# A change to a kernel

A Trainium2 kernel in Tile. Each change is traced through the code before it is run; then its result is given, and at the end why.

## The inputs

From the reference program:

~~~python
kernel_name = 'mk_xattn_ffn_d2_seqx_r4_9ff374'
~~~

The reference program's inputs, by name, type and shape:

~~~text
x: float32 [2, 512, 1024]
ctx_4096: float32 [2, 1024, 1024]
mask_BxSxS2_ff0: float32 [2, 512, 1024]
L0_xattn_x1_scale: float32 [1]
L0_xattn_x1_zp: float32 [1]
L0_xattn_x2_scale: float32 [1]
L0_xattn_x2_zp: float32 [1]
L0_ffn_W: float32 [1024, 1024]
L0_ffn_b: float32 [1024]
L0_ffn_A: float32 [8, 16, 1024]
L0_ffn_B: float32 [8, 1024, 16]
L0_ffn_router_W: float32 [8, 1024]
L0_ffn_router_b: float32 [8]
L1_xattn_wq: float32 [1024, 4096]
L1_xattn_wk: float32 [1024, 1024]
L1_xattn_wv: float32 [1024, 1024]
L1_xattn_wo: float32 [4096, 1024]
L1_ffn_W_up: float32 [1024, 1024]
L1_ffn_gate_w: float32 [4, 1024]
L1_ffn_expert_bias: float32 [4]
L1_ffn_lora_A: float32 [4, 8, 1024]
L1_ffn_lora_B: float32 [4, 1024, 8]
~~~

## The kernel

This version passes the check below.

~~~python
from contextlib import ExitStack
from itertools import chain
import numpy as np
import concourse.bass as bass
import concourse.tile as tile
from concourse import mybir
from concourse._compat import with_exitstack
from concourse.bass import ts
from concourse.masks import make_identity
F32 = mybir.dt.float32
BF16 = mybir.dt.bfloat16
AF = mybir.ActivationFunctionType
ALU = mybir.AluOpType
AX = mybir.AxisListType
P = 128
B, S, D = 2, 512, 1024
S2 = 1024
NH, NKV, DH = 32, 8, 128
GRP = NH // NKV
E0, R0 = 8, 16
E1, R1 = 4, 8
Q_START, Q_END = 179, S - 1
LORA_SCALING = 2.0
EPS = 1e-5
QMAX = 255.0
RND = 12582912.0
QMID = 128.0
NT = S // P
NC = D // P
NKT = S2 // P
HALF = 512
ATT_SCALE = float(np.float32(1.0) / np.sqrt(np.float32(DH)))
@with_exitstack
def decoder_kernel(
    ctx: ExitStack,
    tc: tile.TileContext,
    x_in: bass.AP,
    ctx_in: bass.AP,
    ctxT_in: bass.AP,
    maskT_in: bass.AP,
    qparams: dict,
    w0T: bass.AP,
    b0: bass.AP,
    a0T: bass.AP,
    bl0T: bass.AP,
    r0T: bass.AP,
    rb0: bass.AP,
    wq: bass.AP,
    wk: bass.AP,
    wv: bass.AP,
    wo: bass.AP,
    wupT: bass.AP,
    gaT: bass.AP,
    ebias: bass.AP,
    bl1T: bass.AP,
    cos_in: bass.AP,
    sin_in: bass.AP,
    out: bass.AP,
):
    nc = tc.nc
    const = ctx.enter_context(tc.tile_pool(name="const", bufs=1))
    sb = ctx.enter_context(tc.tile_pool(name="sb", bufs=1))
    ps = ctx.enter_context(tc.tile_pool(name="ps", bufs=2, space=bass.MemoryType.PSUM))
    dr = ctx.enter_context(tc.tile_pool(name="dr", bufs=1, space=bass.MemoryType.DRAM))
    n_tiles = [0]
    def new(shape, tag, bufs, dtype=F32):
        n_tiles[0] += 1
        return sb.tile(list(shape), dtype, tag=tag, name=f"{tag}_{n_tiles[0]}", bufs=bufs)
    def u8(shape, dtype=F32):
        return new(shape, "u8", 14, dtype)
    def u4(shape, dtype=F32):
        return new(shape, "u4", 17, dtype)
    def u2(shape, dtype=F32):
        return new(shape, "u2", 10, dtype)
    def small(shape):
        return new(shape, "small", 16)
    def ps_wide():
        n_tiles[0] += 1
        return ps.tile([P, D], F32, tag="wide", name=f"wide_{n_tiles[0]}", bufs=2)
    def ps_b(shape=(P, HALF), dtype=F32):
        n_tiles[0] += 1
        return ps.tile(list(shape), dtype, tag="b", name=f"b_{n_tiles[0]}", bufs=4)
    def ps_tr():
        return ps_b((P, 4, P))
    def spill(shape, name):
        return dr.tile(list(shape), F32, tag=name, name=name, bufs=1)
    ident = const.tile([P, P], F32, name="ident")
    make_identity(nc, ident)
    eps_t = const.tile([P, 1], F32, name="eps_t")
    nc.gpsimd.memset(eps_t, EPS)
    prefer = const.tile([P, E1], F32, name="prefer")
    for e in range(E1):
        nc.gpsimd.memset(prefer[:, e : e + 1], float(E1 - e))
    sel = const.tile([P, E0], F32, name="sel")
    nc.vector.tensor_reduce(sel, ident.rearrange("p (e r) -> p e r", r=R0), AX.X, ALU.add)
    qp = {}
    for name, ap in qparams.items():
        t = const.tile([P, 1], F32, name=f"qp_{name}")
        nc.gpsimd.dma_start(t, ap.partition_broadcast(P))
        qp[name] = t
    for side in ("x1", "x2"):
        t = const.tile([P, 1], F32, name=f"qp_inv_{side}")
        nc.vector.reciprocal(t, qp[f"{side}_scale"])
        qp[f"{side}_inv"] = t
    c_x1 = const.tile([P, 1], F32, name="c_x1")
    c_x2 = const.tile([P, 1], F32, name="c_x2")
    for c_t, side in ((c_x1, "x1"), (c_x2, "x2")):
        nc.vector.tensor_scalar(c_t, qp[f"{side}_zp"], -1.0, QMID, ALU.mult, ALU.add)
    kc2 = const.tile([P, 1], F32, name="kc2")
    nc.vector.tensor_scalar_mul(kc2, c_x2, float(D))
    s12 = const.tile([P, 1], F32, name="s12")
    nc.vector.tensor_tensor(s12, qp["x1_scale"], qp["x2_scale"], ALU.mult)
    ident_b = const.tile([P, P], BF16, name="ident_b")
    nc.vector.tensor_copy(ident_b, ident)
    ones_b = const.tile([P, P], BF16, name="ones_b")
    nc.vector.memset(ones_b, 1.0)
    rb_t = const.tile([P, E0], F32, name="rb_t")
    nc.gpsimd.dma_start(rb_t, rb0.partition_broadcast(P))
    eb_t = const.tile([P, E1], F32, name="eb_t")
    nc.gpsimd.dma_start(eb_t, ebias.partition_broadcast(P))
    r0_t = const.tile([P, NC, E0], F32, name="r0_t")
    nc.gpsimd.dma_start(r0_t, r0T.rearrange("(c p) e -> p c e", p=P))
    NGA = E1 + E1 * R1
    ga_t = const.tile([P, NC, NGA], F32, name="ga_t")
    nc.gpsimd.dma_start(ga_t, gaT.rearrange("(c p) e -> p c e", p=P))
    cos_t = [const.tile([P, HALF], F32, name="cos_t"), None]
    sin_t = [const.tile([P, HALF], F32, name="sin_t"), None]
    evac = [0]
    def copy_out(dst, src):
        evac[0] += 1
        if evac[0] % 2:
            nc.scalar.copy(dst, src)
        else:
            nc.vector.tensor_copy(dst, src)
    def moments(x_t, mv):
        stats = small([P, 2, 6])
        for i in range(2):
            nc.vector.bn_stats(stats[:, i, :], x_t[:, ts(i, HALF)])
        nc.vector.bn_aggr(mv, stats)
    def scaled(x_t, mean, rstd):
        h = u4([P, D])
        nc.vector.tensor_scalar(h, x_t, mean, rstd, ALU.subtract, ALU.mult)
        return h
    def layernorm(x_t):
        mv = small([P, 2])
        moments(x_t, mv)
        rstd = small([P, 1])
        nc.scalar.activation(rstd, mv[:, 1:2], AF.Sqrt, bias=eps_t)
        nc.vector.reciprocal(rstd, rstd)
        return scaled(x_t, mv[:, 0:1], rstd)
    def all_moments(b):
        mv, ready = small([P, NT, 2]), []
        for t in range(NT):
            moments(rows(b, t), mv[:, t, :])
            yield ready
        rstd = small([P, NT])
        nc.scalar.activation(rstd, mv[:, :, 1], AF.Sqrt, bias=eps_t)
        yield ready
        nc.vector.reciprocal(rstd, rstd)
        ready += [(mv[:, t, 0:1], rstd[:, t : t + 1]) for t in range(NT)]
        yield ready
    def quantized(dst, src, side):
        nc.vector.tensor_scalar(
            src, src, qp[f"{side}_inv"], qp[f"{side}_zp"], ALU.mult, ALU.add
        )
        nc.vector.tensor_scalar(src, src, 0.0, QMAX, ALU.max, ALU.min)
        nc.vector.tensor_scalar(dst, src, RND, RND + QMID, ALU.add, ALU.subtract)
    def transposed(src, dsts):
        tr = ps_wide().rearrange("p (i n) -> p i n", n=P)
        for i in range(NC):
            nc.tensor.transpose(tr[:, i, :], src[:, ts(i, P)], ident)
        nc.scalar.copy(dsts[0], tr[:, 0:4, :])
        nc.vector.tensor_copy(dsts[1], tr[:, 4:8, :])
    def rope(dst, acc, half, scale):
        for _ in rope_steps(dst, acc, half, scale):
            pass
    def rope_steps(dst, acc, half, scale):
        rot = u2([P, HALF])
        nc.scalar.activation(rot[0:64, :], acc[64:128, :], AF.Copy, scale=scale)
        nc.scalar.activation(rot[64:128, :], acc[0:64, :], AF.Copy, scale=scale)
        yield
        nc.vector.scalar_tensor_tensor(
            dst, acc, scale, cos_t[half], ALU.mult, ALU.mult
        )
        nc.vector.tensor_tensor(rot, rot, sin_t[half], ALU.mult)
        nc.vector.tensor_tensor(dst, dst, rot, ALU.add)
    def left_sums(eng, *args):
        return last_of(left_steps(eng, *args))
    def right_sums(eng, *args):
        return last_of(right_steps(eng, *args))
    def last_of(steps):
        for result in steps:
            pass
        return result
    def left_steps(eng, a11, a12, a21, a22, fresh):
        s1 = fresh()
        eng.tensor_tensor(s1, a21, a22, ALU.add)
        yield
        s2 = fresh()
        eng.tensor_tensor(s2, s1, a11, ALU.subtract)
        yield
        eng.tensor_tensor(a21, a11, a21, ALU.subtract)
        yield
        s4 = fresh()
        eng.tensor_tensor(s4, a12, s2, ALU.subtract)
        yield [a11, a12, s4, a22, s1, s2, a21]
    def right_steps(eng, b11, b12, b21, b22, fresh):
        t1 = fresh()
        eng.tensor_tensor(t1, b12, b11, ALU.subtract)
        yield
        t2 = fresh()
        eng.tensor_tensor(t2, b22, t1, ALU.subtract)
        yield
        eng.tensor_tensor(b12, b22, b12, ALU.subtract)
        yield
        t4 = fresh()
        eng.tensor_tensor(t4, b21, t2, ALU.subtract)
        yield [b11, b21, b22, t4, t1, t2, b12]
    def seven(product, emit):
        banks = {}
        for i in (1, 2, 6, 7, 5, 4, 3):
            first = {2: 1, 4: 7, 3: 5}.get(i, i)
            if i == first:
                banks[i] = ps_b()
            acc = banks[first]
            product(i, acc, i == first)
            if i == 1:
                u, c22, c21 = u2([P, HALF]), None, None
                nc.scalar.copy(u, acc)
            elif i == 2:
                emit(0, 0, acc)
            elif i == 6:
                nc.vector.tensor_tensor(u, u, acc, ALU.add)
            elif i == 7:
                c22 = u2([P, HALF])
                nc.vector.tensor_tensor(c22, u, acc, ALU.add)
            elif i == 5:
                nc.vector.tensor_tensor(c22, c22, acc, ALU.add)
                emit(1, 1, c22)
            elif i == 4:
                c21 = u2([P, HALF])
                nc.vector.tensor_tensor(c21, u, acc, ALU.add)
                emit(1, 0, c21)
            else:
                nc.vector.tensor_tensor(u, u, acc, ALU.add)
                emit(0, 1, u)
            yield
    def seven_onto(product, place, order=(1, 6, 2, 7, 5, 4, 3)):
        banks = {}
        for i in order:
            first = {2: 1, 4: 7, 3: 5}.get(i, i)
            if i == first:
                banks[i] = ps_b()
            acc = banks[first]
            product(i, acc, i == first)
            if i == 1:
                u = u2([P, HALF])
                nc.scalar.copy(u, acc)
            elif i == 6:
                nc.vector.tensor_tensor(u, u, acc, ALU.add)
            else:
                c = place(*{2: (0, 0), 7: (1, 1), 5: (1, 1), 4: (1, 0), 3: (0, 1)}[i])
                nc.vector.tensor_tensor(c, c, acc, ALU.add)
                if i != 2 and i != 7:
                    nc.gpsimd.tensor_tensor(c, c, u, ALU.add)
            yield
    def pair(a, b):
        for _ in range(2):
            next(a)
            yield
            next(b)
            yield
        yield from a
        yield from b
    def weave(main, side, every, skip=0):
        for i, _ in enumerate(main):
            if i >= skip and (i - skip) % every == 0:
                next(side, None)
    def advance(stretches, n):
        for _ in range(n):
            next(stretches)
    def accumulate(acc, pairs, start):
        for k, (lhsT, rhs) in enumerate(pairs):
            nc.tensor.matmul(
                acc,
                lhsT,
                rhs,
                start=start and k == 0,
                stop=k == len(pairs) - 1,
                skip_group_check=True,
            )
    def quad_weights(dram, q):
        raw = []
        for mh in range(2):
            for ch in range(2):
                w = u4([P, 4, 256])
                nc.sync.dma_start(w, dram[q, mh, ch])
                raw.append(w)
        return quad_sums(raw)
    def quad_sums(raw):
        return left_sums(nc.vector, *raw, lambda: u4([P, 4, 256]))
    x = [None] * B
    def rows(b, t):
        return x[b][t // 2][:, t % 2, :]
    def halves():
        return [u8([P, 2, D]) for _ in range(2)]
    kT_d = [[spill([P, S2], f"kT{b}_{g}") for g in range(NKV)] for b in range(B)]
    v_d = [[spill([P, NKT, 256], f"v{b}_{g}") for g in range(NKV // 2)] for b in range(B)]
    x_d = [[spill([P, 2, D], f"x{b}_{i}") for i in range(2)] for b in range(B)]
    q_d = [[spill([P, S], f"q{b}_{hd}") for hd in range(NH)] for b in range(B)]
    wo_d = [{i: spill([P, 2, HALF], f"wo{g}_{i}") for i in (4, 5, 6, 7)} for g in range(NKV)]
    def context_quarter(b, ch, kh, queue):
        t = u8([P, 4, HALF])
        queue.dma_start(
            t,
            ctxT_in[b, ts(ch, 4 * P), ts(kh, HALF)].rearrange("(c p) n -> p c n", p=P),
        )
        return t
    def context_sums(quarters):
        return right_sums(nc.vector, *quarters, lambda: u8([P, 4, HALF]))
    def quantized_product(b):
        x[b] = halves()
        for t in range(NT):
            nc.sync.dma_start(rows(b, t), x_in[b, ts(t, P), :])
        q2 = [u8([P, 4, D], BF16) for _ in range(2)]
        for k in range(NKT):
            c_t = u4([P, D])
            nc.sync.dma_start(c_t, ctx_in[b, ts(k, P), :])
            quantized(q2[k // 4][:, k % 4, :], c_t, "x2")
            if k % 2:
                yield
        x1T = u8([P, NC, S], BF16)
        rsum, l1s = [], []
        def turned(t):
            tr = ps_wide().bitcast(BF16)[:, 0 : NC * P].rearrange("p (c n) -> p c n", c=NC)
            for c in range(NC):
                nc.tensor.transpose(tr[:, c, :], l1s[t][:, ts(c, P)], ident_b)
            copy_out(x1T[:, :, ts(t, P)], tr)
        for t in range(NT):
            h = layernorm(rows(b, t))
            l1 = u2([P, D], BF16)
            quantized(l1, h, "x1")
            r = small([P, 1])
            nc.scalar.activation(h, l1, AF.Copy, accum_out=r)
            nc.vector.tensor_scalar(r, r, c_x2, None, ALU.mult)
            rsum.append(r)
            l1s.append(l1)
            if t > 1:
                turned(t - 2)
            yield
        turned(NT - 2)
        yield
        turned(NT - 1)
        cs = ps_wide()
        for n in range(2):
            for k in range(NKT):
                nc.tensor.matmul(
                    cs[:, ts(n, HALF)],
                    ones_b,
                    q2[k // 4][:, k % 4, ts(n, HALF)],
                    start=(k == 0),
                    stop=(k == NKT - 1),
                )
        csum = u4([P, D])
        nc.vector.tensor_scalar(csum, cs, kc2, c_x1, ALU.add, ALU.mult)
        yield
        for t in range(NT):
            acc = ps_wide()
            for n in range(2):
                for c in range(NC):
                    nc.tensor.matmul(
                        acc[:, ts(n, HALF)],
                        x1T[:, c, ts(t, P)],
                        q2[c // 4][:, c % 4, ts(n, HALF)],
                        start=(c == 0),
                        stop=(c == NC - 1),
                    )
            y = u4([P, D])
            nc.vector.scalar_tensor_tensor(y, acc, rsum[t], csum, ALU.add, ALU.add)
            xs = rows(b, t)
            nc.vector.scalar_tensor_tensor(xs, y, s12, xs, ALU.mult, ALU.add)
            yield
    def keys(b, q, ctx_ops, w):
        def group(m):
            def product(i, acc, start):
                accumulate(
                    acc,
                    [(w[i - 1][:, c, ts(m, P)], ctx_ops[i - 1][:, c, :]) for c in range(4)],
                    start,
                )
            def emit(i, j, src):
                dst = u2([P, HALF]) if (i, j) == (0, 0) else src
                rope(dst, src, j, 1.0)
                nc.sync.dma_start(kT_d[b][4 * q + 2 * i + m][:, ts(j, HALF)], dst)
            return seven(product, emit)
        return group(0), group(1)
    def values(b, q, ctx_ops, w):
        def blocks(kp):
            def product(i, acc, start):
                for n in range(2):
                    accumulate(
                        acc[:, ts(n, 256)],
                        [
                            (ctx_ops[i - 1][:, c, ts(2 * kp + n, P)], w[i - 1][:, c, :])
                            for c in range(4)
                        ],
                        start and n == 0,
                    )
            def emit(i, j, src):
                if (i, j) == (0, 0):
                    dst = u2([P, HALF])
                    nc.scalar.copy(dst, src)
                    src = dst
                nc.sync.dma_start(
                    v_d[b][2 * q + i][:, 4 * j + 2 * kp : 4 * j + 2 * kp + 2, :],
                    src.rearrange("p (k n) -> p k n", k=2),
                )
            return seven(product, emit)
        return blocks(0), blocks(1)
    def transposed_norm(b, places, ready=None):
        h = None
        for t in range(NT + 1):
            ahead = None
            if t < NT:
                ahead = scaled(rows(b, t), *ready[t]) if ready else layernorm(rows(b, t))
            if t:
                transposed(h, [places[j][t - 1] for j in range(2)])
            h = ahead
            yield
    def normed(b, tile, n, ready=None):
        if n == 2:
            hs = [tile([P, 4, S]) for _ in range(2)]
            quarters = [[hs[ch][:, :, ts(th, 256)] for ch in range(2)] for th in range(2)]
        else:
            quarters = [[tile([P, 4, 256]) for _ in range(2)] for _ in range(2)]
        steps = transposed_norm(
            b,
            [[quarters[t // 2][j][:, :, ts(t % 2, P)] for t in range(NT)] for j in range(2)],
            ready,
        )
        return quarters, steps
    def token_sums(quarters, fresh):
        return left_sums(
            nc.vector, quarters[0][0], quarters[0][1], quarters[1][0], quarters[1][1], fresh
        )
    def chunk(quarters, c, t):
        return quarters[t // 2][c // 4][:, c % 4, ts(t % 2, P)]
    def matrix(dram, tile, n):
        parts = []
        for i in range(4 // n):
            quarters = []
            for ch in range(2):
                for nh in range(2):
                    t = tile([P, n, HALF])
                    nc.sync.dma_start(
                        t,
                        dram[4 * P * ch + n * P * i : 4 * P * ch + n * P * (i + 1), ts(nh, HALF)].rearrange(
                            "(c p) n -> p c n", p=P
                        ),
                    )
                    quarters.append(t)
            parts.append(right_sums(nc.vector, *quarters, lambda: tile([P, n, HALF])))
        return lambda i, c: parts[c // n][i - 1][:, c % n, :]
    def linear(b, h_ops, w_ops, tT, bl):
        def blocks(s):
            lora = {2: (0, 0), 4: (1, 0), 5: (1, 1), 3: (2, 1)}
            def product(i, acc, start):
                pairs = [
                    (h_ops[i - 1][:, c, ts(s, P)], w_ops(i, c))
                    for c in range(4)
                ]
                if i in lora:
                    th, nh = lora[i]
                    pairs.append((tT()[th][:, ts(s, P)], bl[:, ts(nh, HALF)]))
                accumulate(acc, pairs, start)
            return seven_onto(
                product,
                lambda i, j: rows(b, 2 * i + s)[:, ts(j, HALF)],
                (1, 2, 6, 7, 5, 4, 3),
            )
        return pair(blocks(0), blocks(1))
    def split_tokens(tT, diff):
        nc.vector.tensor_tensor(diff, tT[:, 0:256], tT[:, 256:S], ALU.subtract)
        return tT[:, 0:256], tT[:, 256:S], diff
    def routed(b, quarters, a_t, b_t, result):
        for t in range(NT):
            nc.gpsimd.tensor_tensor(rows(b, t), rows(b, t), b_t, ALU.add)
        qm = small([P, 2, NC])
        for j in range(2):
            cs = slice(4 * j, 4 * j + 4)
            nc.vector.tensor_reduce(
                qm[:, 0, cs], quarters[0][j][:, :, Q_START:], AX.X, ALU.add
            )
            nc.vector.tensor_reduce(
                qm[:, 1, cs], quarters[1][j][:, :, : Q_END - 256], AX.X, ALU.add
            )
        nc.vector.tensor_tensor(qm[:, 0, :], qm[:, 0, :], qm[:, 1, :], ALU.add)
        nc.vector.tensor_scalar_mul(qm[:, 0, :], qm[:, 0, :], 1.0 / (Q_END - Q_START))
        yield
        yield
        racc = ps_b()
        for c in range(NC):
            nc.tensor.matmul(
                racc[:, :E0],
                qm[:, 0, c : c + 1].to_broadcast([P, P]),
                r0_t[:, c, :],
                start=(c == 0),
                stop=(c == NC - 1),
            )
        lg = small([P, E0])
        nc.vector.tensor_tensor(lg, racc[:, :E0], rb_t, ALU.add)
        nmx = small([P, 1])
        nc.vector.tensor_reduce(nmx, lg, AX.X, ALU.max, negate=True)
        ssum = small([P, 1])
        nc.scalar.activation(lg, lg, AF.Exp, bias=nmx, accum_out=ssum)
        nc.vector.reciprocal(ssum, ssum)
        nc.vector.tensor_tensor(lg, lg, sel, ALU.mult)
        rt = small([P, 1])
        nc.vector.tensor_reduce(rt, lg, AX.X, ALU.add)
        nc.vector.tensor_scalar(rt, rt, ssum, LORA_SCALING, ALU.mult, ALU.mult)
        yield
        yield
        yield
        tacc = ps_b()
        for th in range(2):
            for c in range(NC):
                nc.tensor.matmul(
                    tacc[:, ts(th, 256)],
                    a_t[:, c, :],
                    quarters[th][c // 4][:, c % 4, :],
                    start=(c == 0),
                    stop=(c == NC - 1),
                )
        tT, diff = u2([P, S]), u2([P, 256])
        nc.vector.tensor_scalar(tT, tacc, rt, None, ALU.mult)
        result[b] = split_tokens(tT, diff)
        yield
    def queries(q, h_ops, w, later=None):
        def head(m):
            def product(i, acc, start):
                accumulate(
                    acc,
                    [(w[i - 1][:, c, ts(m, P)], h_ops[i - 1][:, c, :]) for c in range(4)],
                    start,
                )
            def finish(i, j, src):
                dst = u2([P, HALF]) if (i, j) == (0, 0) else src
                yield from rope_steps(dst, src, 0, ATT_SCALE)
                nc.sync.dma_start(q_d[j][4 * q + 2 * i + m], dst)
            def emit(i, j, src):
                steps = finish(i, j, src)
                next(steps)
                if later is None:
                    next(steps, None)
                else:
                    later.append(steps)
            return seven(product, emit)
        return head(0), head(1)
    def output_sums(g):
        raw = []
        for kh in range(2):
            t = u8([P, 2, 2, HALF])
            nc.sync.dma_start(
                t,
                wo[ts(2 * g + kh, 2 * P), :].rearrange("(i p) (j n) -> p j i n", p=P, j=2),
            )
            raw.append(t)
        sums = u8([P, 2, 2, HALF])
        places = iter([sums[:, 0], sums[:, 1], raw[1][:, 0]])
        ops = right_sums(
            nc.vector, raw[0][:, 0], raw[0][:, 1], raw[1][:, 0], raw[1][:, 1], lambda: next(places)
        )
        for i in (4, 5, 6, 7):
            nc.sync.dma_start(wo_d[g][i], ops[i - 1])
    def output_operand(g, i):
        t = u4([P, 2, HALF])
        if i < 4:
            kh, nh = {1: (0, 0), 2: (1, 0), 3: (1, 1)}[i]
            nc.sync.dma_start(
                t,
                wo[ts(2 * g + kh, 2 * P), ts(nh, HALF)].rearrange("(i p) n -> p i n", p=P),
            )
        else:
            nc.sync.dma_start(t, wo_d[g][i])
        return t
    def over_partitions(src, op, negate=False):
        src = src.rearrange("p (q t) -> p t q", t=NT)
        tr = ps_wide()[:, 0:HALF].rearrange("p (t q) -> p t q", t=NT)
        for t in range(NT):
            nc.tensor.transpose(tr[:, t, :], src[:, t, :], ident)
        r = small([P, NT])
        nc.vector.tensor_reduce(r, tr, AX.X, op, negate=negate)
        return r
    def to_row(col):
        n_tiles[0] += 1
        row = dr.tile([S], F32, tag="row", name=f"row_{n_tiles[0]}", bufs=8)
        nc.scalar.dma_start(row.rearrange("(p t) -> p t", t=NT), col)
        return row
    def from_row(row):
        t = u2([P, S])
        nc.scalar.dma_start(t, row.partition_broadcast(P))
        return t
    mask = [None] * 4
    class Head:
        def __init__(self, n, kv, oT):
            self.b, self.hd = n // NH, n % NH
            self.kT, self.v = kv
            self.oT = oT
            self.qT = u2([P, S])
            nc.sync.dma_start(self.qT, q_d[self.b][self.hd])
            self.e = []
        def scores(self, j):
            if j % 2 == 0:
                self.e.append(u8([P, 4, S]))
            sc = ps_wide()
            for n in range(2):
                nc.tensor.matmul(
                    sc[:, ts(n, HALF)],
                    self.kT[:, ts(2 * j + n, P)],
                    self.qT,
                    start=True,
                    stop=True,
                )
            if self.hd == 0:
                mask[j] = u4([P, 2, S])
                nc.sync.dma_start(
                    mask[j],
                    maskT_in[self.b, ts(j, 2 * P), :].rearrange("(k p) q -> p k q", p=P),
                )
            js = slice(2 * (j % 2), 2 * (j % 2) + 2)
            nc.vector.tensor_tensor(
                self.e[j // 2][:, js, :], sc.rearrange("p (k q) -> p k q", k=2), mask[j], ALU.add
            )
        def tree(self):
            e = self.e
            m = self.m = u4([P, 2, S])
            nc.vector.tensor_tensor(m, e[0][:, 0:2, :], e[0][:, 2:4, :], ALU.max)
            yield
            nc.vector.tensor_tensor(m, m, e[1][:, 0:2, :], ALU.max)
            yield
            nc.vector.tensor_tensor(m, m, e[1][:, 2:4, :], ALU.max)
            yield
            nc.vector.tensor_tensor(m[:, 0, :], m[:, 0, :], m[:, 1, :], ALU.max)
            yield
        def turn_maximum(self):
            self.nmx = over_partitions(self.m[:, 0, :], ALU.max, True)
            self.nmx = to_row(self.nmx)
        def turn_sum(self):
            den = over_partitions(self.d[:, 0, :], ALU.add)
            nc.vector.reciprocal(den, den)
            self.den = to_row(den)
        def place_maximum(self):
            self.nmf = ps_b()
            nc.scalar.copy(self.nmf, self.nmx)
        def exponential(self, j):
            e = self.e[j]
            nc.vector.tensor_tensor(
                e, e, self.nmf.unsqueeze(1).to_broadcast([P, 4, S]), ALU.add
            )
            nc.scalar.activation(e, e, AF.Exp)
            if j == 0:
                d = self.d = u4([P, 2, S])
                nc.gpsimd.tensor_tensor(d, e[:, 0:2, :], e[:, 2:4, :], ALU.add)
            else:
                d = self.d
                nc.gpsimd.tensor_tensor(d, d, e[:, 0:2, :], ALU.add)
                nc.gpsimd.tensor_tensor(d, d, e[:, 2:4, :], ALU.add)
                nc.gpsimd.tensor_tensor(d[:, 0, :], d[:, 0, :], d[:, 1, :], ALU.add)
        def attend(self, j):
            if j == 0:
                self.acc = ps_b()
            for k in range(4 * j, 4 * j + 4):
                nc.tensor.matmul(
                    self.acc,
                    self.v[:, k, :],
                    self.e[j][:, k % 4, :],
                    start=(k == 0),
                    stop=(k == NKT - 1),
                )
            if j:
                nc.scalar.copy(self.oT, self.acc)
        def normalize(self):
            nc.gpsimd.tensor_tensor(self.oT, self.oT, self.den, ALU.mult)
    def projection(b, o_ops, w_ops):
        for s in range(2):
            def product(i, acc, start):
                accumulate(
                    acc,
                    [(o_ops[i - 1][:, h, ts(s, P)], w_ops[i][:, h, :]) for h in range(2)],
                    start,
                )
            yield from seven_onto(product, lambda i, j: rows(b, 2 * i + s)[:, ts(j, HALF)])
    def attention(extra):
        total = B * NH
        heads, outs, kv = {}, {}, {}
        stretches = iter(())
        def begin(n):
            if n >= total:
                return
            gg = n // GRP
            if gg not in kv:
                b, g = gg // NKV, gg % NKV
                kT = u4([P, S2])
                nc.sync.dma_start(kT, kT_d[b][g])
                v = u4([P, NKT, DH])
                nc.sync.dma_start(v, v_d[b][g // 2][:, :, ts(g % 2, DH)])
                kv[gg] = kT, v
                outs[gg] = u8([P, GRP, S])
            heads[n] = Head(n, kv[gg], outs[gg][:, n % GRP, :])
        begin(0)
        for n in range(-2, total + GRP + 1):
            new, mid, old = heads.get(n + 2), heads.get(n + 1), heads.get(n)
            begin(n + 3)
            if new:
                for j in range(4):
                    new.scores(j)
            yield
            if n - 1 in heads:
                heads.pop(n - 1).normalize()
            if n == GRP - 1 or n == NH:
                x[n // NH] = halves()
                for t, d in zip(x[n // NH], x_d[n // NH]):
                    nc.sync.dma_start(t, d)
            if GRP <= n <= total and n % GRP == 0:
                oT = outs.pop(n // GRP - 1)
                sums = u8([P, 3, 2, 256])
                places = iter(range(3))
                o_ops = left_sums(
                    nc.gpsimd,
                    oT[:, 0:2, 0:256],
                    oT[:, 2:4, 0:256],
                    oT[:, 0:2, 256:S],
                    oT[:, 2:4, 256:S],
                    lambda: sums[:, next(places)],
                )
                following = n // GRP - 1, o_ops
            tree = new.tree() if new else iter(())
            k = (n - 1) % GRP
            if n > GRP and k == 0:
                gg, o_ops = following
                stretches = projection(gg // NKV, o_ops, dict(w_ops))
            for _ in range(3 + k % 2):
                next(stretches, None)
                next(tree, None)
            if n > GRP and gg + 1 < B * NKV:
                for i in {2: (1, 6, 2), 3: (7, 5, 4, 3)}.get(k, ()):
                    w_ops[i] = output_operand((gg + 1) % NKV, i)
            for _ in range(extra.pop(n, 0)):
                next(extra["products"])
                next(tree, None)
            if n == GRP:
                w_ops = {i: output_operand(0, i) for i in (1, 6, 2, 7, 5, 4, 3)}
            for steps in (tree, *extra["later"]):
                for _ in steps:
                    pass
            extra["later"].clear()
            yield
            if mid:
                mid.place_maximum()
            if old:
                old.turn_sum()
                old.attend(0)
            if mid:
                mid.exponential(0)
            if old:
                old.den = from_row(old.den)
            if new:
                new.turn_maximum()
            if mid:
                mid.exponential(1)
            if new:
                new.nmx = from_row(new.nmx)
            if old:
                old.attend(1)
            yield
    def gated(quarters):
        zT, diff = u2([P, S]), u2([P, 256])
        gaccs = []
        for t in range(NT):
            if t % 2 == 0:
                gacc2 = ps_b((P, 2, 256))
            gacc = gacc2[:, t % 2]
            for c in range(NC):
                nc.tensor.matmul(
                    gacc[:, :NGA],
                    chunk(quarters, c, t),
                    ga_t[:, c, :],
                    start=(c == 0),
                    stop=(c == NC - 1),
                )
            gaccs.append(gacc)
        zs = []
        for t, gacc in enumerate(gaccs):
            lg = small([P, E1])
            nc.vector.tensor_tensor(lg, gacc[:, :E1], eb_t, ALU.add)
            mx = small([P, 1])
            nc.vector.tensor_reduce(mx, lg, AX.X, ALU.max)
            nc.vector.tensor_scalar(lg, lg, mx, None, ALU.is_equal)
            nc.vector.tensor_tensor(lg, lg, prefer, ALU.mult)
            nc.vector.tensor_reduce(mx, lg, AX.X, ALU.max)
            nc.vector.tensor_scalar(lg, lg, mx, None, ALU.is_equal)
            if t % 2 == 0:
                z2 = u2([P, 2, P])
                nc.gpsimd.memset(z2, 0.0)
            z = z2[:, t % 2]
            nc.vector.tensor_tensor(
                z[:, : E1 * R1].rearrange("p (e r) -> p e r", r=R1),
                gacc[:, E1:NGA].rearrange("p (e r) -> p e r", r=R1),
                lg.unsqueeze(2).to_broadcast([P, E1, R1]),
                ALU.mult,
            )
            zs.append(z)
        yield
        tr = ps_tr()
        for t, z in enumerate(zs):
            nc.tensor.transpose(tr[:, t, :], z, ident)
        nc.vector.tensor_copy(zT, tr.rearrange("p t n -> p (t n)"))
        yield split_tokens(zT, diff)
    ctx.enter_context(tc.manual_schedule(engines={mybir.EngineType.PE}))
    wk_raw = [[u4([P, 4, 256]) for _ in range(4)] for _ in range(2)]
    ctx_raw = [u8([P, 4, HALF]) for _ in range(4)]
    def load_weight(q, mh, ch):
        nc.sync.dma_start(wk_raw[q][2 * mh + ch], wk[q, mh, ch])
    def load_context(queue, ch, kh, cs):
        queue.dma_start(
            ctx_raw[2 * ch + kh][:, cs, :],
            ctxT_in[0, ts(ch, 4 * P), ts(kh, HALF)].rearrange("(c p) n -> p c n", p=P)[:, cs, :],
        )
    for c in range(4):
        cs = slice(c, c + 1)
        nc.sync.dma_start(wk_raw[0][0][:, cs, :], wk[0, 0, 0][:, cs, :])
        load_context(nc.scalar, 0, 0, cs)
    load_weight(0, 0, 1)
    load_context(nc.scalar, 1, 0, slice(0, 2))
    load_context(nc.sync, 1, 0, slice(2, 4))
    load_weight(1, 0, 0)
    load_weight(1, 0, 1)
    nc.sync.dma_start(cos_t[0], cos_in[:, 0:HALF])
    nc.sync.dma_start(sin_t[0], sin_in[:, 0:HALF])
    for ch in range(2):
        load_weight(0, 1, ch)
        load_context(nc.sync, ch, 1, slice(0, 4))
    late = u4([P, 2, HALF])
    nc.sync.dma_start(late[:, 0, :], cos_in[:, HALF:S2])
    nc.sync.dma_start(late[:, 1, :], sin_in[:, HALF:S2])
    cos_t[1], sin_t[1] = late[:, 0, :], late[:, 1, :]
    for ch in range(2):
        load_weight(1, 1, ch)
    ctx_ops = [ctx_raw[0], ctx_raw[2]] + [None] * 5
    w = [wk_raw[q][0:2] + [None] * 5 for q in range(2)]
    first = [keys(0, q, ctx_ops, w[q]) for q in range(2)]
    with tc.manual_schedule(engines={mybir.EngineType.DVE}):
        rights = right_steps(nc.vector, *ctx_raw, lambda: u8([P, 4, HALF]))
        lefts = left_steps(nc.vector, *wk_raw[0], lambda: u4([P, 4, 256]))
        advance(rights, 2)
        advance(lefts, 2)
        for g in first[0]:
            next(g)
        next(first[0][0])
        next(rights)
        next(lefts)
        next(first[0][1])
        w[0][:] = next(lefts)
        ctx_ops[:] = next(rights)
        for _ in range(2):
            for g in first[1]:
                next(g)
    w[1][:] = quad_sums(wk_raw[1])
    side = chain(quantized_product(0), quantized_product(1))
    for b in range(B):
        if b == 1:
            ctx_raw = [context_quarter(1, ch, kh, nc.scalar) for ch in range(2) for kh in range(2)]
            w = quad_weights(wk, 0)
            ctx_ops = context_sums(ctx_raw)
        for i, stage in enumerate((keys, keys, values, values)):
            if b == 0 and i < 2:
                main = chain(*first[i])
            else:
                main = pair(*stage(b, i % 2, ctx_ops, w))
            weave(main, side, 2, 8 if b == 0 and i == 0 else 0)
            if i < 3 and (b, i) != (0, 0):
                w = quad_weights((wk, wv)[(i + 1) // 2], (i + 1) % 2)
            if i == 1 and b == 1:
                for _ in side:
                    pass
                ab_t = u8([P, 2, D])
                a_t, b_t = ab_t[:, 0].rearrange("p (c m) -> p c m", c=NC), ab_t[:, 1]
                nc.sync.dma_start(a_t, a0T.rearrange("(c p) m -> p c m", p=P))
                nc.gpsimd.dma_start(b_t, b0.partition_broadcast(P))
                tT = [None] * B
                hs, steps = normed(0, u8, 2)
                side = chain(steps, routed(0, hs, a_t, b_t, tT))
    for _ in side:
        pass
    def eights():
        places = (t[:, 2 * i : 2 * i + 2, :] for t in (u8([P, 4, S]), u8([P, 4, S])) for i in range(2))
        return lambda: next(places).rearrange("p c (i n) -> p (c i) n", i=2)
    hb = [[], []]
    def query_norm(b):
        hb[b] = [u8([P, 4, S]) for _ in range(2)]
        return transposed_norm(
            b, [[hb[b][j][:, :, ts(t, P)] for t in range(NT)] for j in range(2)]
        )
    bl_t = u8([P, D])
    nc.sync.dma_start(bl_t, bl0T)
    w_ops = matrix(w0T, u4, 2)
    for b in range(B):
        main = linear(b, token_sums(hs, eights()), w_ops, lambda: tT[b], bl_t)
        if b == 0:
            hs, steps = normed(1, u8, 2)
            side = chain(steps, routed(1, hs, a_t, b_t, tT))
        else:
            side = query_norm(0)
        weave(main, side, 1 + b, 3)
        for _ in side:
            pass
    def put_away(b):
        for t, d in zip(x[b], x_d[b]):
            nc.sync.dma_start(d, t)
    put_away(0)
    w = [quad_weights(wq, 0), quad_weights(wq, 1)]
    side = query_norm(1)
    h_ops = [hb[0][0], hb[0][1]] + [None] * 5
    early = [head for q in range(2) for head in queries(q, h_ops, w[q])]
    for _ in range(2):
        for head in early:
            next(head)
            next(side, None)
    put_away(1)
    h_ops[:] = right_sums(
        nc.vector, hb[0][0], hb[1][0], hb[0][1], hb[1][1], lambda: u8([P, 4, HALF])
    )
    later = []
    for q in range(NH // 4):
        heads = (
            early[2 * q : 2 * q + 2]
            if q < 2
            else queries(q, h_ops, w, later if q == NH // 4 - 1 else None)
        )
        main = chain(*heads) if q < 2 else pair(*heads)
        for g in ((0,), (1,), (2,), (3,), (4,), (5,), (6, 7), ())[q]:
            output_sums(g)
        if q < NH // 4 - 1:
            for _ in main:
                pass
            if q > 0:
                w = quad_weights(wq, q + 1)
    extra = {-2: 3, -1: 2, 0: 2, 1: 2, 2: 2, 3: 2, 4: 1}
    steps = attention({**extra, "products": main, "later": later})
    with tc.manual_schedule(
        engines={
            mybir.EngineType.DVE,
            mybir.EngineType.Activation,
            mybir.EngineType.Pool,
        }
    ):
        for _ in range(3 * (B * NH - 5)):
            next(steps)
        stats = all_moments(0)
        for _ in range(NT):
            for _ in range(2):
                next(steps)
            ready = next(stats)
            next(steps)
        next(steps)
        next(stats)
        next(steps)
        next(stats)
        hs, norms = normed(0, u8, 2, ready)
        next(norms)
        next(steps)
    for _ in range(2):
        next(steps)
        for _ in range(2):
            next(steps)
            next(norms)
    gates = gated(hs)
    next(gates)
    for _ in range(2):
        next(steps)
    zTs = [next(gates), None]
    bl_t = u4([P, D])
    nc.sync.dma_start(bl_t, bl1T)
    w_ops = matrix(wupT, u8, 4)
    main = linear(0, token_sums(hs, lambda: u4([P, 4, 256])), w_ops, lambda: zTs[0], bl_t)
    advance(main, 4)
    for _ in range(3):
        next(steps)
    advance(main, 3)
    for _ in steps:
        pass
    hs, norms = normed(1, u4, 4)
    weave(main, norms, 1, 2)
    for _ in norms:
        pass
    for t in range(NT):
        nc.sync.dma_start(out[0, ts(t, P), :], rows(0, t))
    gates = gated(hs)
    next(gates)
    main = linear(1, token_sums(hs, lambda: u4([P, 4, 256])), w_ops, lambda: zTs[1], bl_t)
    advance(main, 2)
    zTs[1] = next(gates)
    for _ in main:
        pass
    for t in range(NT):
        nc.sync.dma_start(out[1, ts(t, P), :], rows(1, t))
def rope_tables():
    inv = (1.0 / np.float32(10000.0) ** (np.arange(0, DH, 2, dtype=np.float32) / DH)).astype(
        np.float32
    )
    ang = np.arange(S2, dtype=np.float32)[None, :] * inv[:, None]
    cos, sin = np.cos(ang), np.sin(ang)
    return (
        np.ascontiguousarray(np.concatenate([cos, cos]), np.float32),
        np.ascontiguousarray(np.concatenate([-sin, sin]), np.float32),
    )
def kernel(**inputs):
    import concourse.bacc as bacc
    from concourse.bass_utils import run_bass_kernel_spmd
    a = {k: np.asarray(v) for k, v in inputs.items()}
    cos, sin = rope_tables()
    lora1 = np.zeros((P, D), np.float32)
    lora1[: E1 * R1] = a["L1_ffn_lora_B"].transpose(0, 2, 1).reshape(E1 * R1, D)
    def by_quad(w):
        n = w.shape[1] // HALF
        return w.reshape(2, 4, P, n, 2, HALF // 2).transpose(3, 4, 0, 2, 1, 5)
    given = {
        "x_in": a["x"],
        "ctx_in": a["ctx_4096"],
        "ctxT_in": a["ctx_4096"].transpose(0, 2, 1),
        "maskT_in": a["mask_BxSxS2_ff0"].transpose(0, 2, 1),
        "x1_scale": a["L0_xattn_x1_scale"],
        "x1_zp": a["L0_xattn_x1_zp"],
        "x2_scale": a["L0_xattn_x2_scale"],
        "x2_zp": a["L0_xattn_x2_zp"],
        "w0T": a["L0_ffn_W"].T,
        "b0": a["L0_ffn_b"],
        "a0T": a["L0_ffn_A"].reshape(E0 * R0, D).T,
        "bl0T": a["L0_ffn_B"].transpose(0, 2, 1).reshape(E0 * R0, D),
        "r0T": a["L0_ffn_router_W"].T,
        "rb0": a["L0_ffn_router_b"],
        "wq": by_quad(a["L1_xattn_wq"]),
        "wk": by_quad(a["L1_xattn_wk"]),
        "wv": by_quad(a["L1_xattn_wv"]),
        "wo": a["L1_xattn_wo"],
        "wupT": a["L1_ffn_W_up"].T,
        "gaT": np.concatenate(
            [a["L1_ffn_gate_w"].T, a["L1_ffn_lora_A"].reshape(E1 * R1, D).T], axis=1
        ),
        "ebias": a["L1_ffn_expert_bias"],
        "bl1T": lora1,
        "cos_in": cos,
        "sin_in": sin,
    }
    nc = bacc.Bacc("TRN2", target_bir_lowering=False, num_devices=1)
    arrays, aps = {}, {}
    for name, arr in given.items():
        arr = np.ascontiguousarray(arr)
        arrays[f"in_{name}_dram"] = arr
        aps[name] = nc.dram_tensor(
            f"in_{name}_dram", arr.shape, mybir.dt.from_np(arr.dtype), kind="ExternalInput"
        ).ap()
    qparams = {k: aps.pop(k) for k in ("x1_scale", "x1_zp", "x2_scale", "x2_zp")}
    y = nc.dram_tensor("out_0_dram", (B, S, D), F32, kind="ExternalOutput").ap()
    with tile.TileContext(nc) as tc:
        decoder_kernel(tc, qparams=qparams, out=y, **aps)
    r = run_bass_kernel_spmd(nc, [arrays], core_ids=[0])
    return r.results[0]["out_0_dram"]
~~~

## The check

Each version is built for the chip and then run in the instruction-level simulator with its race detector on. The run must end, and the outputs must be finite and agree with the reference within bounds. A version can fail by a data race, a semaphore race, a deadlock, NaN or inf, wrong values, a read of memory that it has not written, or a refusal by the build. The simulator fills memory that was never written with NaN and refuses most reads of bytes that still belong to an earlier tile. Tile gives a tile its slot at its first write; tiles of one tag take their slots in the order in which the code first writes them, while other ready work may be reordered; a deadlock over slots is found when the kernel is built.

## Change 1, to the kernel above

~~~diff
--- before.py
+++ after.py
@@ -172,9 +172,9 @@
         nc.scalar.copy(dsts[0], tr[:, 0:4, :])
         nc.vector.tensor_copy(dsts[1], tr[:, 4:8, :])
     def rope(dst, acc, half, scale):
-        for _ in rope_steps(dst, acc, half, scale):
+        for _ in rope_steps(dst, acc, half, scale, nc.vector):
             pass
-    def rope_steps(dst, acc, half, scale):
+    def rope_steps(dst, acc, half, scale, eng):
         rot = u2([P, HALF])
         nc.scalar.activation(rot[0:64, :], acc[64:128, :], AF.Copy, scale=scale)
         nc.scalar.activation(rot[64:128, :], acc[0:64, :], AF.Copy, scale=scale)
@@ -182,8 +182,8 @@
         nc.vector.scalar_tensor_tensor(
             dst, acc, scale, cos_t[half], ALU.mult, ALU.mult
         )
-        nc.vector.tensor_tensor(rot, rot, sin_t[half], ALU.mult)
-        nc.vector.tensor_tensor(dst, dst, rot, ALU.add)
+        eng.tensor_tensor(rot, rot, sin_t[half], ALU.mult)
+        eng.tensor_tensor(dst, dst, rot, ALU.add)
     def left_sums(eng, *args):
         return last_of(left_steps(eng, *args))
     def right_sums(eng, *args):
@@ -545,7 +545,8 @@
                 )
             def finish(i, j, src):
                 dst = u2([P, HALF]) if (i, j) == (0, 0) else src
-                yield from rope_steps(dst, src, 0, ATT_SCALE)
+                eng = nc.vector if later is None else nc.gpsimd
+                yield from rope_steps(dst, src, 0, ATT_SCALE, eng)
                 nc.sync.dma_start(q_d[j][4 * q + 2 * i + m], dst)
             def emit(i, j, src):
                 steps = finish(i, j, src)
@@ -694,6 +695,10 @@
         total = B * NH
         heads, outs, kv = {}, {}, {}
         stretches = iter(())
+        def rotate():
+            for rotation in extra["later"]:
+                next(rotation, None)
+            extra["later"].clear()
         def begin(n):
             if n >= total:
                 return
@@ -739,33 +744,35 @@
             if n > GRP and k == 0:
                 gg, o_ops = following
                 stretches = projection(gg // NKV, o_ops, dict(w_ops))
-            for _ in range(3 + k % 2):
+            for _ in range(3 + k % 2 if n > GRP else 0):
                 next(stretches, None)
                 next(tree, None)
             if n > GRP and gg + 1 < B * NKV:
                 for i in {2: (1, 6, 2), 3: (7, 5, 4, 3)}.get(k, ()):
                     w_ops[i] = output_operand((gg + 1) % NKV, i)
             for _ in range(extra.pop(n, 0)):
+                for _ in range(2):
+                    next(tree, None)
                 next(extra["products"])
-                next(tree, None)
             if n == GRP:
                 w_ops = {i: output_operand(0, i) for i in (1, 6, 2, 7, 5, 4, 3)}
-            for steps in (tree, *extra["later"]):
-                for _ in steps:
-                    pass
-            extra["later"].clear()
+            for _ in tree:
+                pass
+            rotate()
             yield
             if mid:
                 mid.place_maximum()
             if old:
                 old.turn_sum()
                 old.attend(0)
+            elif new:
+                new.turn_maximum()
             if mid:
                 mid.exponential(0)
             if old:
                 old.den = from_row(old.den)
-            if new:
-                new.turn_maximum()
+                if new:
+                    new.turn_maximum()
             if mid:
                 mid.exponential(1)
             if new:
@@ -775,22 +782,20 @@
             yield
     def gated(quarters):
         zT, diff = u2([P, S]), u2([P, 256])
-        gaccs = []
+        gaccs = ps_wide().rearrange("p (t n) -> p t n", t=NT)
         for t in range(NT):
-            if t % 2 == 0:
-                gacc2 = ps_b((P, 2, 256))
-            gacc = gacc2[:, t % 2]
             for c in range(NC):
                 nc.tensor.matmul(
-                    gacc[:, :NGA],
+                    gaccs[:, t, :NGA],
                     chunk(quarters, c, t),
                     ga_t[:, c, :],
                     start=(c == 0),
                     stop=(c == NC - 1),
                 )
-            gaccs.append(gacc)
+            yield
         zs = []
-        for t, gacc in enumerate(gaccs):
+        for t in range(NT):
+            gacc = gaccs[:, t, :]
             lg = small([P, E1])
             nc.vector.tensor_tensor(lg, gacc[:, :E1], eb_t, ALU.add)
             mx = small([P, 1])
@@ -945,8 +950,62 @@
                 pass
             if q > 0:
                 w = quad_weights(wq, q + 1)
-    extra = {-2: 3, -1: 2, 0: 2, 1: 2, 2: 2, 3: 2, 4: 1}
+    extra = {-2: 3, -1: 3, 0: 2, 1: 2, 2: 2, 3: 1, 4: 1}
     steps = attention({**extra, "products": main, "later": later})
+    stats = all_moments(0)
+    last = {"zT": [None] * B, "w": [None] * 7, "h": [None] * 7}
+    def turn_away():
+        last["ready"] = next(stats)
+        put_away(0)
+        hs = [u8([P, 4, S]) for _ in range(2)]
+        last["hs"] = [[hs[ch][:, :, ts(th, 256)] for ch in range(2)] for th in range(2)]
+    def fetch_half(i):
+        last["rows"] = u8([P, 2, D])
+        nc.sync.dma_start(last["rows"], x_d[0][i])
+    def scale_row(t):
+        mean, rstd = last["ready"][t]
+        r = last["rows"][:, t % 2, :]
+        nc.vector.tensor_scalar(r, r, mean, rstd, ALU.subtract, ALU.mult)
+    def turn_row(t):
+        transposed(
+            last["rows"][:, t % 2, :],
+            [last["hs"][t // 2][j][:, :, ts(t % 2, P)] for j in range(2)],
+        )
+    def fetch_weight(i, ch, nh):
+        t = last["w"][i - 1] = u8([P, 4, HALF])
+        nc.sync.dma_start(
+            t,
+            wupT[ts(ch, 4 * P), ts(nh, HALF)].rearrange("(c p) n -> p c n", p=P),
+        )
+    def fetch_rows():
+        x[0] = halves()
+        for t, d in zip(x[0], x_d[0]):
+            nc.sync.dma_start(t, d)
+    def begin_map():
+        hs = last["hs"]
+        last["h"][:2] = hs[0]
+        last["gates"] = gated(hs)
+    hooks = {(42, 0): [lambda: next(stats)], (42, 1): [turn_away]}
+    for t in range(NT):
+        hooks[(38 + t, 1)] = [lambda: next(stats)]
+    for i in range(2):
+        n = 44 + 4 * i
+        hooks[(n, 2)] = [lambda i=i: fetch_half(i)]
+        hooks[(n + 1, 1)] = [lambda i=i: scale_row(2 * i)]
+        hooks[(n + 2, 1)] = [lambda i=i: turn_row(2 * i), lambda i=i: scale_row(2 * i + 1)]
+        hooks[(n + 3, 1)] = [lambda i=i: turn_row(2 * i + 1)]
+    hooks[(61, 2)] = [
+        lambda: fetch_weight(1, 0, 0),
+        lambda: fetch_weight(2, 1, 0),
+        fetch_rows,
+        begin_map,
+    ]
+    hooks[(62, 1)] = [lambda: advance(last["gates"], 4)]
+    hooks[(62, 2)] = [
+        lambda: next(last["gates"]),
+        lambda: fetch_weight(7, 0, 1),
+        lambda: fetch_weight(3, 1, 1),
+    ]
     with tc.manual_schedule(
         engines={
             mybir.EngineType.DVE,
@@ -954,49 +1013,49 @@
             mybir.EngineType.Pool,
         }
     ):
-        for _ in range(3 * (B * NH - 5)):
+        for i in range(3 * (B * NH + 2)):
             next(steps)
-        stats = all_moments(0)
-        for _ in range(NT):
-            for _ in range(2):
-                next(steps)
-            ready = next(stats)
-            next(steps)
-        next(steps)
-        next(stats)
-        next(steps)
-        next(stats)
-        hs, norms = normed(0, u8, 2, ready)
-        next(norms)
-        next(steps)
+            n, phase = divmod(i, 3)
+            for act in hooks.get((n - 2, phase), ()):
+                act()
+            if (n - 2, phase) == (63, 1):
+                zTs = [next(last["gates"]), None]
+                h_ops, parts = last["h"], last["w"]
+                w_ops = lambda i, c: parts[i - 1][:, c, :]
+                bl_t = u4([P, D])
+                nc.sync.dma_start(bl_t, bl1T)
+                main = linear(0, h_ops, w_ops, lambda: zTs[0], bl_t)
+                advance(main, 2)
+    h_ops[:] = token_sums(last["hs"], lambda: u4([P, 4, 256]))
     for _ in range(2):
         next(steps)
-        for _ in range(2):
-            next(steps)
-            next(norms)
-    gates = gated(hs)
-    next(gates)
-    for _ in range(2):
-        next(steps)
-    zTs = [next(gates), None]
-    bl_t = u4([P, D])
-    nc.sync.dma_start(bl_t, bl1T)
-    w_ops = matrix(wupT, u8, 4)
-    main = linear(0, token_sums(hs, lambda: u4([P, 4, 256])), w_ops, lambda: zTs[0], bl_t)
-    advance(main, 4)
-    for _ in range(3):
-        next(steps)
-    advance(main, 3)
+    parts[:] = right_sums(
+        nc.vector, parts[0], parts[6], parts[1], parts[2], lambda: u8([P, 4, HALF])
+    )
+    advance(main, 5)
     for _ in steps:
         pass
     hs, norms = normed(1, u4, 4)
-    weave(main, norms, 1, 2)
-    for _ in norms:
+    gates = gated(hs)
+    def turned_and_gated():
+        next(norms)
+        yield
+        next(norms)
+        yield
+        for _ in range(3):
+            next(norms)
+            next(gates)
+            yield
+        next(gates)
+        yield
+        next(gates)
+        yield
+    side = turned_and_gated()
+    weave(main, side, 1)
+    for _ in side:
         pass
     for t in range(NT):
         nc.sync.dma_start(out[0, ts(t, P), :], rows(0, t))
-    gates = gated(hs)
-    next(gates)
     main = linear(1, token_sums(hs, lambda: u4([P, 4, 256])), w_ops, lambda: zTs[1], bl_t)
     advance(main, 2)
     zTs[1] = next(gates)
~~~

### Trace

1. The diff in order.
- `rope_steps` takes `eng` for its last two ops; `finish` gives `nc.gpsimd` when `later` is set (u2 tiles).
- `rotate()` replaces the drain of `extra["later"]`. Tree pacing changes and `turn_maximum` moves.
- `gated` uses one `ps_wide()` (2 banks) instead of two `b` tiles and yields per token tile.
- `extra` counts become 3,3,2,2,2,1,1.
- Hooks put `x[0]` in DRAM at head 42, normalize it from DRAM into two u8 tiles, then fetch `wupT` (u8), `x[0]`, and run the gates at heads 61-63.
- `linear(0, …)` starts at (63,1) from lists filled later. The second batch's gates are woven into the first map.

2. Is the Pool legal in `rope_steps`? For (0,0), `src` is a PSUM bank, but PSUM is read only by the two `nc.scalar.activation` lines and `nc.vector.scalar_tensor_tensor(dst, acc, …)`. The `eng` lines touch `rot`, `sin_t[0]` and `dst`, all SBUF; `dst` is a fresh u2 for (0,0), otherwise `c22`, `c21` or `u`. The Trainium skill bars GpSimd from PSUM, and no such operand appears. `rope_steps` yields once, so the one `next(rotation, None)` in `rotate` runs the rest and the q_d store. Closed.

3. Do the products run out? `pair` yields 4+5+5 = 14, and 3+3+2+2+2+1+1 = 14. PSUM `b` slots: at n=2, b7 and b5 stay open for 4 and 3; phase 2 adds `nmf` and `acc`, four of four. At n=-1: b's bank 1/2 until `rotate`, a6, a7, which is three. At n=0, u2 holds `u` twice, c22, c21, two `rot`, qT 3, and one nmx, eight of ten. It fits.

4. Tree and maximum: `for _ in tree` still drains before `turn_maximum` in phase 2. With `old`, it runs after `from_row(old.den)`; without, in the `elif new`. Each new head meets exactly one, and `new.nmx = from_row(new.nmx)` follows. For n ≤ 4 the skipped `next(stretches, None)` acted on an empty iterator, since `stretches` is first set at n=5. Closed.

5. Is `x[0]` final when its moments are taken? Group 7 is set at n=32, and its projection (14 yields) runs 3+4+3+4 over n=33..36. The moments run at (38..41,1), the root at (42,0), and the sixth `next(stats)` in `turn_away` gives `ready`. `put_away(0)` then stores x_d[0]; its earlier read was at n=3. `fetch_half` at (44,2) and (48,2) reads x_d[0] after that store through a tracked DRAM tile. `scale_row(t)` for t=0..3 falls at 45, 46, 49, 50 and `turn_row` at 46, 47, 50, 51. The second half replaces `last["rows"]` only at 48. Values are consistent.

6. u8 has 14 slots and DVE follows program order here, so a blocked slot would stall. The usual peak at n=4k: e tiles 6, oT and sums of two groups 4, x.
- n=44, phases 0-1: 10 + x 4 = 14; `rows` and hs are unwritten.
- n=46, phase 1: e 6, oT10, sums10, oT11, x[1] 2, rows 1, hs 2 = 14.
- n=48, phase 0: 10 + x[1] 2 + hs 2 = 14; `rows` was last read at (47,1).
- n=60: e 6 + 4 + 2 + 2 = 14.
Exactly full each time, with each needed release earlier in program order.

7. At (61,2): e62 and e63 take 4, oT14, sums14, oT15 take 3, x[1] 2, hs 2 = 11. Weights 1 and 2 make 13, and the first half of x[0] makes 14. Does the second half deadlock? It waits on the SP queue for e62, released by `attend` at n=62. No head still needs a later SP load: qT, kT and v of 62 and 63 were issued earlier, and the row transfers use `nc.scalar`. After 62 the total is 13; weight 7 makes 14, and weight 3 waits for e63 at n=63. Products at (63,1) use only i=1, hence weight 1. No cycle.

8. At n=64, sums15: oT14, sums14, oT15, sums15, x 4, hs 2, weights 4 = 14. Then phase 1 ends projection 14, freeing two. `right_sums` wants three new tiles, giving 15. Does t4 hang? t1 and t2 fit; t4 comes last. `advance(main, 5)` runs a2, b2, a6, a7, a5, using indices 2, 6, 7, 5; t4 serves i=4 only. On PE, a4 comes after `for _ in steps`, whose projection 15 frees oT15 and sums15. DVE is outside manual order by then, so the projection's adds can pass the waiting t4, and no u8 tile is first written between. It closes by order.

9. PSUM there: after a5, banks 7 and 5 of main stay open (2); projection 15 needs at most 2 at once, so four of four. At n=64 main's two banks from (63,1) plus projection 14's 7 and 5 are also four. It fits, with every release by an earlier product's consumer.

10. Strassen indices: `last["h"][:2]` is hs[0][0], hs[0][1] = a11, a12. `right_sums(parts[0], parts[6], parts[1], parts[2])` is (0,0), (0,1), (1,0), (1,1) = b11, b12, b21, b22, and the returned list keeps b11 first. Replacement through `[:]` reaches the generator, which indexes late. i=1 used b11 and a11, which neither sum alters. `x[0]` is reloaded unscaled before place(0,0).

11. `gated`: t sits at columns 256t, two groups per bank. Each ends its c loop before the next `start`; the Trainium skill says first_mm clears bits, not data, so finished sums survive. Yields: four, then z, then the split: `advance(…,4)`, (62,2), (63,1) match. `wide` has two slots; the gate tile holds one from (62,1) to (62,2), leaving one for `turn_sum`. `z2` is memset whole before the transpose.

12. Second batch: `side` has seven yields, main has 14-7 = 7 left. Norms run five times. Gate t=0 follows the third norm, by which rows 0 and 1 are turned; t=1, 2, 3 follow the fourth, the fifth and the last. `wide` again needs two slots. u4 live: sums 3, bl_t 1, hs 4, scaled 2, below 17. Closed.

13. No fault was met. The riskiest access is the t4 write at 15 live u8 tiles; the line that closes it is `for _ in steps:` standing before the a4 product in `weave(main, side, 1)`. The full u8 pool near heads 46-48 is the second risk. The forecast is a pass, with slot deadlock as the main remainder.

Verdict before the run: it passes the check (chance of passing: 82 in 100).

### Result

The version passed the check.

## Why change 1 passed

A near version deadlocked:

~~~text
DeadlockException: Deadlock detected!
Tile u8_2282_9765 (needed by I-9769, InstTensorTensor from kernel.py::631) is waiting for a slot of tag 'u8' of pool 'sb' (bufs=14); all of that tag's slots are held by u8_1561_7055, u8_1562_7056, u8_1817_8014, u8_1818_8015, u8_2084_9020, u8_2182_9394, u8_2227_9566, u8_2230_9575, u8_2251_9652, u8_2253_9656, u8_2256_9665, u8_2259_9675, u8_2278_9754, u8_2279_9756.
Tile wide_2290_9794 (needed by I-9795, InstMatmult from kernel.py::590) is waiting for a slot of tag 'wide' of pool 'ps' (bufs=2); all of that tag's slots are held by wide_2283_9766, wide_2284_9770.
[cut]
~~~

From that version to this one (the hunks that bear on the fault; 8 others are left out):

~~~diff
--- before.py
+++ after.py
@@ -986,10 +989,16 @@
     for t in range(NT):
         hooks[(38 + t, 1)] = [lambda: next(stats)]
-        hooks[(43 + 3 * t, 2)] = [lambda t=t: fetch_row(t)]
-        hooks[(45 + 3 * t, 1)] = [lambda t=t: scale_row(t)]
-        hooks[(46 + 3 * t, 1)] = [lambda t=t: turn_row(t)]
-    hooks[(59, 2)] = [lambda: fetch_weight(1, 0, 0)]
-    hooks[(60, 2)] = [lambda: fetch_weight(2, 1, 0)]
-    hooks[(61, 2)] = [fetch_rows, begin_map]
+    for i in range(2):
+        n = 44 + 4 * i
+        hooks[(n, 2)] = [lambda i=i: fetch_half(i)]
+        hooks[(n + 1, 1)] = [lambda i=i: scale_row(2 * i)]
+        hooks[(n + 2, 1)] = [lambda i=i: turn_row(2 * i), lambda i=i: scale_row(2 * i + 1)]
+        hooks[(n + 3, 1)] = [lambda i=i: turn_row(2 * i + 1)]
+    hooks[(61, 2)] = [
+        lambda: fetch_weight(1, 0, 0),
+        lambda: fetch_weight(2, 1, 0),
+        fetch_rows,
+        begin_map,
+    ]
     hooks[(62, 1)] = [lambda: advance(last["gates"], 4)]
     hooks[(62, 2)] = [
~~~

The most fragile place is the u8 pool (14 slots) at head 61. `hooks[(61, 2)]` fetches the first two `wupT` weights only after that turn's `old.attend(0)` and `old.attend(1)`, the last readers of head 61's two score tiles.

Ids and code place the near version's stop at n=61. It fetched the weights at `(59, 2)` and `(60, 2)`. The held tiles, matched by their ids to the order in which the code creates them, are x[1] two, hs two, oT14, oT15, sums14, head 61 two, head 62 two, head 63's first one, and weights u8_2251 and u8_2278: 14. The waiting u8_2282 is head 63's second score tile, written by `self.e[j // 2][:, js, :]` in `scores`.

Its scores then hold both wide slots, so the `nc.tensor.transpose` in `over_partitions`, likely head 61's `turn_sum`, cannot get wide_2290. That stands before head 61's `attend` on PE, whose schedule is manual, so head 61's tiles are never released.

In the passing version the same point holds 2+2+3+6 = 13. The weights come after head 61's two go: 11+2 = 13. The slot rule comes from the message and the check's text.

On a chip. No chip run of this version is shown, and a pass in the simulator leaves that open.

The trace in hindsight. Step 7 decided it, with 11 tiles before the weights at (61,2), and step 6's counts support it. Step 6 is false in "n=44, phases 0-1: 10 + x 4 = 14": `put_away(0)` at (42,1) is the last access to x[0], so x holds 2 and the sum is at most 12. "Exactly full each time" is therefore false; 46, 48 and 60 do reach 14. Step 6 also misplaces the peak at n=48: the sums tile of group 11 is first written in phase 1, so phase 0 holds 13 and phase 1 holds 14. Step 13 names t4 and heads 46-48 as the risks, while the near run broke at head 61. The pass settles the doubts over slots in steps 6 to 9, t4 included. No step rested on left-out lines.

To carry over. When prefetches are hooked into a full pool in a pipelined loop, recount the live tiles at each following first write of that tag, and check that the releasing reader comes before the fetch in program order, or that it waits neither for the fetch nor for a later first write of that tag.
